# A change to a kernel

A Trainium2 kernel in raw Bass. Each change is traced through the code before it is run; then its result is given, and at the end why.

## The kernel

This version passes the check below. Parts that the changes do not touch are left out, as marked.

~~~python
from contextlib import ExitStack
import numpy as np
import concourse.bass as bass
from concourse import mybir
F32 = mybir.dt.float32
BF16 = mybir.dt.bfloat16
U32 = mybir.dt.uint32
U8 = mybir.dt.uint8
ALU = mybir.AluOpType
ACT = mybir.ActivationFunctionType
AX = mybir.AxisListType
B, L, D = 16, 128, 128
CTX = 77
SEQ = 4
TOK = SEQ * L
GROUPS = B // SEQ
DI, NS, RANK, CONV = 256, 16, 8, 4
HALF = DI // 128
HEADS, DH = 16, 8
EXPERTS, HID = 8, 512
SLICES = HID // 128
# ... lines 22 to 27 stand in the diff
    ("dt_w0", DI), ("dt_w1", DI), ("out_w0", HALF * D), ("out_w1", HALF * D),
    ("conv_w0", HALF * CONV), ("conv_w1", HALF * CONV), ("conv_b0", HALF), ("conv_b1", HALF),
    ("dt_b0", HALF), ("dt_b1", HALF), ("a_log0", HALF * NS), ("a_log1", HALF * NS),
# ... lines 31 to 44 left out
class Chain:
    def __init__(self, engine, semaphore, base=0):
        self.engine, self.semaphore, self.base, self.n = engine, semaphore, base, 0
    def mark(self, instruction):
        instruction.then_inc(self.semaphore, 1)
        self.n += 1
        return self.n
    def wait(self, n):
# ... lines 53 to 59 stand in the diff
        def sb(name, shape, dt=F32):
            return ctx.enter_context(nc.sbuf_tensor(name, shape, dt))
        semaphores = {}
        def S(name):
            if name not in semaphores:
                semaphores[name] = ctx.enter_context(nc.semaphore(name))
            return semaphores[name]
        ps = ctx.enter_context(nc.psum_tensor("ps", [128, 8, 512], F32))
        pw = sb("pw", [128, WIDTH])
        sel = sb("sel", [96, 2 * NS, 128], BF16)
        moe_in = sb("moe_in", [128, 2, EXPERTS, HID])
# ... lines 71 to 82 stand in the diff
        rs = sb("rs", [128, TOK])
        xp = sb("xp", [128, HALF, SEQ, CONV - 1 + L])
# ... lines 85 to 141 stand in the diff
        idle = sb("idle", [128, 1])
        LN_EPS = sb("ln_eps", [128, 1])
        block = ctx.enter_context(nc.Block())
        DBU = (slice(2, 4), slice(6, 8))
        NORMS = 7
        @block.sync
        def _(sp):
# ... lines 149 to 151 left out
            sp.dma_start(x_in[:, :], x_t[:, 0:TOK]).then_inc(S("x_in"), 16)
            sp.dma_start(ctx_in[:, :], ctx_t[:, 0:SEQ * CTX]).then_inc(S("ctx_in"), 16)
            with sp.Fori(1, GROUPS) as g:
                sp.wait_ge(S("x_used"), g)
                sp.dma_start(x_in[:, :], x_t[:, bass.ts(g, TOK)]).then_inc(S("x_in"), 16)
                sp.wait_ge(S("ctx_used"), g)
                sp.dma_start(ctx_in[:, :], ctx_t[:, bass.ts(g, SEQ * CTX)]).then_inc(S("ctx_in"), 16)
            sp.sem_inc(S("out_free"), 1)
            with sp.Fori(0, GROUPS) as g:
                sp.wait_ge(S("out_ready"), g + 1)
                sp.dma_start(out[:, bass.ts(g, TOK)], yout[:, :]).then_inc(S("stored"), 16)
                sp.wait_ge(S("stored"), g * 16 + 16)
                sp.sem_inc(S("out_free"), 1)
        @block.gpsimd
        def _(pool):
# ... lines 167 to 172 stand in the diff
                    pool.wait_ge(S("seeded"), turn + 1)
                    for n in range(NS):
                        pool.wait_ge(S("hc"), turn * NS + n + 1)
                        if n:
# ... lines 177 to 182 stand in the diff
                if i < NORMS:
                    nth, cth = g * NORMS + i, g * (NORMS - 2) + i - 2
                else:
                    nth, cth = g + GROUPS * NORMS, g + GROUPS * (NORMS - 2)
                if i >= 2:
                    gate()
                    pe.matmul(ps[:, 0, :], W("center"), src, start=True, stop=True).then_inc(S("centred"), 1)
                pe.wait_ge(S("squared"), nth + 1)
                pe.matmul(ps[:, 1, :], W("mean"), sq[:, :], start=True, stop=True).then_inc(S("var"), 1)
            def mamba(l, g, src):
# ... lines 193 to 197 left out
                for bank, a, n in ((4, 0, RANK), (5, RANK, 2 * NS)):
                    for h in range(HALF):
                        mm = pe.matmul(ps[0:n, bank, :], W(f"x_w{l}")[:, h * 40 + a:h * 40 + a + n], u[:, h, :],
# ... lines 201 to 216 left out
                for h in range(HALF):
                    mm = pe.matmul(ps[:, 4, :], W(f"out_w{l}")[:, h * D:(h + 1) * D], yacc[:, h, :],
                                   start=(h == 0), stop=(h == HALF - 1))
                mm.then_inc(S("mamba_out"), 1)
            def experts(l, g, src, gates_ready):
                def down(i):
# ... lines 223 to 226 left out
                    mm = pe.matmul(ps[:, 2 + e % 2, :], moe_out[:, l, e, f, :], gelu[:, i % 4, :],
                                   start=(f == 0), stop=(f == SLICES - 1))
                    mm.then_inc(S(f"down{l}"), 1)
                def spread(e):
# ... lines 231 to 234 left out
                    for j in range(SEQ):
                        mm = pe.matmul(ps[:, 4 + e % 2, j * L:(j + 1) * L],
# ... lines 237 to 249 left out
            def values(src, n, bank, w, rows):
                for j in range(SEQ):
                    mm = pe.matmul(ps[0:rows, bank, j * D:(j + 1) * D], src[:, j * rows:(j + 1) * rows], w,
                                   start=True, stop=True)
                mm.then_inc(S(n), 1)
            def attend(a, g, keys, halves):
# ... lines 256 to 316 stand in the diff
                mamba(0, g, xn[:, :])
                norm(1, g, None, None)
                pe.wait_ge(S("n1"), g + 1)
                for j in range(SEQ):
                    mm = pe.matmul(ps[:, 6, j * EXPERTS:(j + 1) * EXPERTS], xm[:, j * L:(j + 1) * L], W("gate0"),
                                   start=True, stop=True)
                mm.then_inc(S("logits0"), 1)
                pe.wait_ge(S("moe_in0"), 32)
                experts(0, g, xm[:, :], lambda: pe.wait_ge(S("gates0"), g + 1))
                norm(2, g, res[:, :], lambda: pe.wait_ge(S("res2"), g + 1))
                pe.wait_ge(S("n2"), g + 1)
                pe.matmul(ps[:, 0, :], W("xq"), x1[:, :], start=True, stop=True).then_inc(S("q_mm_x"), 1)
                pe.matmul(ps[:, 1, :], W("xk"), x1[:, :], start=True, stop=True).then_inc(S("k_mm_x"), 1)
                pe.wait_ge(S("ctx_in"), g * 16 + 16)
                pe.matmul(ps[:, 2, 0:SEQ * CTX], W("xk"), ctx_in[:, :], start=True, stop=True).then_inc(S("k_mm_x"), 1)
                values(x1[:, :], "v_mm_x", 3, W("xv"), L)
                values(ctx_in[:, :], "v_mm_x", 4, W("xv"), CTX)
# ... lines 334 to 340 stand in the diff
                values(x2[:, :], "v_mm_f", 3, W("fv"), L)
                pe.wait_ge(S("q_squared"), g + 1)
# ... lines 343 to 359 stand in the diff
                norm(5, g, res[:, :], lambda: pe.wait_ge(S("res5"), g + 1))
                pe.wait_ge(S("n5"), g + 1)
                pe.matmul(ps[:, 0, :], W("rq"), x4[:, :], start=True, stop=True)
                pe.matmul(ps[:, 1, :], W("rqs"), x4[:, :], start=True, stop=True).then_inc(S("q_mm_r"), 1)
                pe.matmul(ps[:, 2, 0:SEQ * CTX], W("rk"), ctx_in[:, :], start=True, stop=True)
                pe.matmul(ps[:, 3, 0:SEQ * CTX], W("rks"), ctx_in[:, :], start=True, stop=True).then_inc(S("k_mm_r"), 1)
# ... lines 366 to 372 stand in the diff
            for t in range(TILES):
                mm = pe.matmul(ps[:, 6, t * EXPERTS:(t + 1) * EXPERTS], x5[:, t * L:(t + 1) * L], W("gate1"),
                               start=True, stop=True)
            mm.then_inc(S("logits1"), 1)
# ... lines 377 to 382 left out
            with pe.Fori(0, GROUPS) as g:
                pe.wait_ge(S("x5_group"), g + 1)
                experts(1, g, x5g[:, :], lambda: pe.wait_ge(S("gates1"), g + 1))
                norm(7, g, res[:, :], lambda: pe.wait_ge(S("res7"), g + 1))
        @block.scalar
        def _(act):
            def norm(i, g, src, wait):
                if i < NORMS:
                    nth, cth = g * NORMS + i, g * (NORMS - 2) + i - 2
                else:
                    nth, cth = g + GROUPS * NORMS, g + GROUPS * (NORMS - 2)
                if i >= 2:
                    act.wait_ge(S("centred"), cth + 1)
                    src = ps[:, 0, :]
                else:
                    wait()
                act.activation(sq[:, :], src, ACT.Square).then_inc(S("squared"), 1)
                if i >= 2:
                    act.wait_ge(S("var"), nth + 1)
                    act.activation(rs[:, :], ps[:, 1, :], ACT.Ln, bias=LN_EPS[:, 0:1]).then_inc(S("log"), 1)
                else:
                    act.wait_ge(S("guarded"), g * 2 + i + 1)
                    act.activation(rs[:, :], rs[:, :], ACT.Ln).then_inc(S("log"), 1)
                act.wait_ge(S("log"), nth + 1)
                act.activation(rs[:, :], rs[:, :], ACT.Exp, scale=-0.5).then_inc(S("rsqrt"), 1)
            def mamba(l, g):
# ... lines 409 to 415 left out
                for m in range(HALF):
                    act.wait_ge(S("conv"), turn * HALF + m + 1)
                    act.activation(u[:, m, :], cv[:, m, :], ACT.Silu,
                                   bias=W(f"conv_b{l}")[:, m:m + 1]).then_inc(S("u_ready"), 1)
# ... lines 420 to 422 left out
                for m in range(HALF):
                    ins = act.activation(yacc[:, m, :], u[:, m, :], ACT.Copy, scale=W(f"d{l}")[:, m:m + 1])
                ins.then_inc(S("seeded"), 1)
                for m in range(HALF):
                    act.wait_ge(S("dt_mm"), turn * HALF + m + 1)
                    ins = act.activation(ab[:, m, :], ps[:, 6 + m, :], ACT.Abs, bias=W(f"dt_b{l}")[:, m:m + 1])
# ... lines 429 to 434 left out
                for n in range(NS):
                    if n >= 2:
                        act.wait_ge(S("scan"), turn * NS + n - 1)
                    for m in range(HALF):
                        ins = act.activation(dA[:, n % 2, m, :, 1:], seqs(dl[:, m, :])[:, :, 1:], ACT.Exp,
                                             scale=a_neg[:, l, m, n:n + 1])
                    ins.then_inc(S("decay"), 1)
            def experts(l, g):
                for i in range(EXPERTS * SLICES):
# ... lines 444 to 448 left out
                    if f == 3:
                        act.wait_ge(S(f"gate_spread{l}"), g * EXPERTS + e + 1)
                        if e >= 2:
                            act.wait_ge(S(f"weighted{l}"), g * EXPERTS + e - 1)
                        act.activation(gate_sb[:, e % 2, :], ps[:, 4 + e % 2, :],
                                       ACT.Copy).then_inc(S(f"gate_copied{l}"), 1)
# ... lines 455 to 479 stand in the diff
            act.activation(tmp[:, 0:1], W("temp"), ACT.Abs).then_inc(S("temp"), 1)
            act.wait_ge(S("temp"), 1)
            act.activation(tmp[:, 1:2], tmp[:, 0:1], ACT.Exp, scale=-1.0).then_inc(S("temp"), 1)
            act.wait_ge(S("temp"), 2)
            act.activation(tmp[:, 2:3], tmp[:, 1:2], ACT.Ln, bias=W("ones")[:, 0:1]).then_inc(S("temp"), 1)
            act.wait_ge(S("vector_setup"), 1)
            with act.Fori(0, GROUPS) as g:
# ... lines 487 to 489 left out
                norm(1, g, res[:, :], lambda: act.wait_ge(S("res1"), g + 1))
                act.wait_ge(S("gate_shift"), g + 1)
                act.activation(rl[:, 0:SEQ, 0:8], rl[:, 0:SEQ, 0:8], ACT.Exp).then_inc(S("gate_exp"), 1)
# ... lines 493 to 495 left out
                for i in range(4):
                    act.activation(qm[:, i, :], ps[:, 0, :], ACT.Identity, bias=bqm[:, i:i + 1],
                                   scale=W("head_mask")[:, i:i + 1]).then_inc(S("q_masked_x"), 1)
# ... lines 499 to 501 left out
                act.activation(qf[:, :], ps[:, 0, :], ACT.Identity, bias=W("fbq")).then_inc(S("q_biased"), 1)
                act.activation(sq[:, :], ps[:, 0, :], ACT.Square, bias=W("fbq")).then_inc(S("q_squared"), 1)
                act.wait_ge(S("q_norm"), g + 1)
                act.activation(rs[:, :], ps[:, 2, :], ACT.Ln).then_inc(S("q_log"), 1)
                act.wait_ge(S("q_log"), g + 1)
                act.activation(rs[:, :], rs[:, :], ACT.Exp, scale=-0.5).then_inc(S("q_rsqrt"), 1)
# ... lines 508 to 515 stand in the diff
                attend("r", g, CTX, 1, 1.0)
                norm(6, g, None, None)
            act.wait_ge(S("pick_shift"), 1)
            act.activation(r1[:, :], r1[:, :], ACT.Exp).then_inc(S("pick_exp"), 1)
# ... lines 520 to 523 left out
        def _(dve):
            def norm(i, g, src, dst, ready):
                if i < NORMS:
                    nth, cth = g * NORMS + i, g * (NORMS - 2) + i - 2
                else:
                    nth, cth = g + GROUPS * NORMS, g + GROUPS * (NORMS - 2)
                if i < 2:
                    dve.wait_ge(S("var"), nth + 1)
                    dve.tensor_scalar(rs[:, :], ps[:, 1, :], 1e-24 / D, None, ALU.max).then_inc(S("guarded"), 1)
                else:
                    src = ps[:, 0, :]
                dve.wait_ge(S("rsqrt"), nth + 1)
                dve.tensor_tensor(dst, src, rs[:, :], ALU.mult).then_inc(S(ready), 1)
            def mamba(l, g, c):
# ... lines 538 to 540 left out
                for tap in range(CONV):
                    for m in range(HALF):
                        src = xp[:, m, :, tap:tap + L]
                        dst = seqs(cv[:, m, :])
# ... lines 545 to 550 left out
                        ins = dve.scalar_tensor_tensor(dst, src, coef, dst, ALU.mult, ALU.add)
# ... lines 552 to 590 left out
                for n in range(NS):
# ... lines 592 to 597 left out
                    dve.tensor_tensor(hc[:, n % 2, :, :], hs[:, n % 2, :].rearrange("p (h t) -> p h t", h=HALF),
                                      ps[:, 1:2, :].broadcast_to([128, HALF, TOK]), ALU.mult).then_inc(S("hc"), 1)
# ... lines 600 to 603 left out
                dve.tensor_tensor(yacc[:, :, :], yacc[:, :, :], sz[:, :, :], ALU.mult).then_inc(S("gated"), 1)
            def experts(l, g, c, first):
                for e in range(EXPERTS):
                    dve.wait_ge(S(f"down{l}"), g * 32 + e * SLICES + SLICES)
                    dve.wait_ge(S(f"gate_copied{l}"), g * EXPERTS + e + 1)
                    dve.tensor_tensor(weighted, ps[:, 2 + e % 2, :], gate_sb[:, e % 2, :],
                                      ALU.mult).then_inc(S(f"weighted{l}"), 1)
                    dve.wait_ge(S(f"weighted{l}"), g * EXPERTS + e + 1)
                    ins = dve.tensor_tensor(res[:, :], weighted, first if e == 0 else res[:, :], ALU.add)
                    if e < EXPERTS - 1:
# ... lines 614 to 633 stand in the diff
                        dve.wait_ge(S(f"scores_read{a}"), g * steps + k + 1)
                        c.link(dve.tensor_reduce(top, s3, AX.X, ALU.max))
                        dve.tensor_tensor(s3, s3, top.unsqueeze(2).broadcast_to([128, 4 * per, keys]),
                                          ALU.subtract).then_inc(S(f"shifted{a}"), 1)
                    else:
                        c.link(dve.tensor_reduce(top.rearrange("p (q i) -> p q i", q=4), src, AX.X, ALU.max))
# ... lines 640 to 659 stand in the diff
                    m = c.mark(dve.max(v8[:, t, :], values[:, t, :]))
                c.wait(m)
                dve.memset(idle[:, :], 0.0)
                for t in range(tiles):
                    m = c.mark(dve.max_index(i8[:, t, :], v8[:, t, :], values[:, t, :]))
                c.wait(m)
                c.link(dve.tensor_copy(f8[:, 0:tiles, :], i8[:, 0:tiles, :]))
            c = Chain(dve, S("dve_setup"))
# ... lines 668 to 675 stand in the diff
            dve.tensor_scalar(bqm[:, :], W("head_mask"), W("xbq"), None, ALU.mult)
            dve.wait_ge(S("temp"), 3)
            c.link(dve.tensor_scalar(tmp[:, 3:4], W("temp"), 0.0, tmp[:, 2:3], ALU.max, ALU.add))
            dve.tensor_scalar(spm[:, :], W("head_mask"), tmp[:, 3:4], None, ALU.mult)
# ... lines 680 to 686 stand in the diff
                c = Chain(dve, S("dve_order"), g * DVE_LINKS)
                norm(0, g, x_in[:, :], xn[:, :], "n0")
                mamba(0, g, c)
                dve.wait_ge(S("mamba_out"), g * 2 + 1)
                dve.tensor_tensor(res[:, :], ps[:, 4, :], xn[:, :], ALU.add).then_inc(S("res1"), 1)
# ... lines 692 to 714 left out
                dve.tensor_tensor(gt[:, :, :], gt[:, :, :], t8[:, 0:SEQ, :], ALU.add).then_inc(S("gates0"), 1)
                dve.tensor_scalar(qf[:, :], x_in[:, :], 2.0, None, ALU.mult).then_inc(S("x_used"), 1)
                dve.wait_ge(S("x_used"), g + 1)
                experts(0, g, c, qf[:, :])
                norm(2, g, None, x1[:, :], "n2")
                dve.wait_ge(S("k_mm_x"), g * 2 + 1)
                dve.tensor_scalar(kt[:, :, 0:L], seqs(ps[:, 1, :]), W("xbk"), None, ALU.add)
# ... lines 722 to 757 stand in the diff
                                         W("fbrs").unsqueeze(1).broadcast_to([128, SEQ, 17]), ALU.add))
                c.mark(dve.tensor_reduce(r1[:, 0:SEQ], rl[:, 0:SEQ, 0:ROUTED], AX.X, ALU.max))
                c.link(dve.tensor_reduce(r2[:, 0:SEQ], rl[:, 0:SEQ, ROUTED:], AX.X, ALU.max))
# ... lines 761 to 775 left out
                c.link(dve.tensor_tensor(rl[:, 0:SEQ, ROUTED:], rl[:, 0:SEQ, ROUTED:],
                                         r2[:, SEQ:2 * SEQ].unsqueeze(2).broadcast_to([128, SEQ, SHARED]), ALU.mult))
                w0, w1 = rl[:, 0:SEQ, ROUTED], rl[:, 0:SEQ, ROUTED + 1]
# ... lines 779 to 787 stand in the diff
                norm(4, g, None, x3[:, :], "n4")
                mamba(1, g, c)
                dve.wait_ge(S("mamba_out"), g * 2 + 2)
                dve.tensor_tensor(res[:, :], ps[:, 4, :], x3[:, :], ALU.add).then_inc(S("res5"), 1)
# ... lines 792 to 804 left out
                dve.wait_ge(S("k_mm_r"), g + 1)
                ka = qt[:, 0:SEQ * CTX].rearrange("p (s t) -> p s t", s=SEQ)
# ... lines 807 to 814 stand in the diff
                norm(6, g, None, x5[:, bass.ts(g, TOK)], "n6")
                dve.wait_ge(S("n6"), g + 1)
# ... lines 817 to 821 left out
            dve.tensor_tensor(r1[:, :], v8[:, :, 1], v8[:, :, 0], ALU.subtract).then_inc(S("pick_shift"), 1)
            iota = W("iota").unsqueeze(1).broadcast_to([128, TILES, EXPERTS])
            for k in range(2):
                ins = dve.tensor_tensor(oh[:, :, k, :].rearrange("p e t -> p t e"),
                                        f8[:, :, k:k + 1].broadcast_to([128, TILES, EXPERTS]), iota, ALU.is_equal)
            ins.then_inc(S("picked"), 1)
# ... lines 828 to 837 left out
            for k, dst in ((0, gt_all), (1, t8)):
                done = c.mark(dve.tensor_tensor(dst[:, :, :], rank[:, :, k, :].rearrange("p e t -> p t e"),
# ... lines 840 to 877 left out
def kernel(**inputs):
# ... lines 879 to 884 left out
    def halves(m):
# ... lines 886 to 889 left out
    def rows(m):
# ... lines 891 to 931 left out
    args = [nc.dram_tensor(n, arrays[n].shape, _mybir.dt.from_np(arrays[n].dtype), kind="ExternalInput").ap()
            for n in _ORDER]
    args.append(nc.dram_tensor("out", (D, B * L), F32, kind="ExternalOutput").ap())
# ... lines 935 to 937 left out
~~~

## The check

Each version is built for the chip and then run in the instruction-level simulator with its race detector on. The run must end, and the outputs must be finite and agree with the reference within bounds. A version can fail by a data race, a semaphore race, a deadlock, NaN or inf, wrong values, a read of memory that it has not written, or a refusal by the build. The simulator fills memory that was never written with NaN and refuses most reads of bytes that still belong to an earlier tile. The race detector takes semaphore waits and drains, with what follows from them, as order. Queue order serves between TensorE's matmuls and transposes, except in the row-tile case below; on another engine it does not order a compute instruction's write after an earlier compute instruction's read, whatever the distance. It also counts as data races, when nothing orders them, two engines on one PSUM bank and 32-partition quadrant, reads included; two matmuls from different row tiles of one tiling mode into one bank and quadrant; and two Pool instructions in which different Q7 cores both read or both write the same 16 partitions, the cores being counted from each operand's start partition. A wait on an engine's compute instruction covers its earlier compute instructions. Most reads of SBUF or PSUM bytes last written under another tensor's name are refused, padding included.

## Change 1, to the kernel above

~~~diff
--- before.py
+++ after.py
@@ -22,6 +22,7 @@
 CAPACITY = 640
 TILES = B
 ROUTED, SHARED = 15, 2
+VALUES_AT = 32
 NEG = float(np.finfo(np.float32).min)
 PARAMS = [
     ("in_w0", 2 * DI), ("in_w1", 2 * DI), ("x_w0", HALF * 40), ("x_w1", HALF * 40),
@@ -53,7 +54,7 @@
         self.engine.wait_ge(self.semaphore, self.base + n)
     def link(self, instruction):
         self.wait(self.mark(instruction))
-DVE_LINKS = 113
+DVE_LINKS = 96
 DVE_LINKS_2 = 7
 def decoder_kernel(nc, x_t, ctx_t, params, selectors, w_in, w_out, mask, out):
     with ExitStack() as ctx:
@@ -71,12 +72,8 @@
         moe_out = sb("moe_out", [128, 2, EXPERTS, SLICES, D])
         x_in = sb("x_in", [128, TOK])
         ctx_in = sb("ctx_in", [128, SEQ * CTX])
-        xn = sb("xn", [128, TOK])
-        x1 = sb("x1", [128, TOK])
-        x2 = sb("x2", [128, TOK])
-        x3 = sb("x3", [128, TOK])
-        x4 = sb("x4", [128, TOK])
-        xm = x4
+        xn = x1 = x3 = sb("odd_result", [128, TOK])
+        xm = x2 = x4 = sb("even_result", [128, TOK])
         x5 = sb("x5", [128, B * L])
         res = sb("res", [128, TOK])
         sq = sb("sq", [128, TOK])
@@ -85,57 +82,70 @@
         shared = sb("shared", [128, 6 * HALF * TOK])
         sz, cv, u, dl, dtu, yacc = (
             shared[:, i * HALF * TOK:(i + 1) * HALF * TOK].rearrange("p (h t) -> p h t", h=HALF) for i in range(6))
-        dtl = sb("dtl", [RANK, TOK])
         bcs = sb("bcs", [96, TOK], BF16)
         bc_hi = sb("bc_hi", [32, TOK], BF16)
-        bc_r = sb("bc_r", [32, TOK])
+        bc_r, dtl = sq[0:32, :], rs[0:RANK, :]
         a_neg = sb("a_neg", [128, 2, HALF, NS])
         dA = sb("dA", [128, 2, HALF, SEQ, L])
-        arena = sb("arena", [128, 8192])
+        arena = sb("arena", [128, 4096])
         def part(a, n):
             return arena[:, a:a + n]
         ab = part(0, 1024).rearrange("p (h t) -> p h t", h=HALF)
         u1 = part(1024, 1024).rearrange("p (h t) -> p h t", h=HALF)
         lb = part(2048, 1024).rearrange("p (h t) -> p h t", h=HALF)
         rb = part(3072, 1024).rearrange("p (h t) -> p h t", h=HALF)
-        hs = part(4096, 2048).rearrange("p (s n) -> p s n", s=2)
-        hc = part(6144, 2048).rearrange("p (s h t) -> p s h t", s=2, h=HALF)
+        hs = part(0, 2048).rearrange("p (s n) -> p s n", s=2)
+        hc = part(2048, 2048).rearrange("p (s h t) -> p s h t", s=2, h=HALF)
         gelu = part(0, 2048).rearrange("p (s t) -> p s t", s=4)
         gate_sb = part(2048, 1024).rearrange("p (s t) -> p s t", s=2)
         weighted = part(3072, 512)
-        sc = part(0, 4096).rearrange("p (s n) -> p s n", s=2)
-        pr = part(4096, 4096).rearrange("p (s n) -> p s n", s=2)
+        pr = part(0, 4096).rearrange("p (s n) -> p s n", s=2)
         qm = shared[:, 0:4 * TOK].rearrange("p (i t) -> p i t", i=4)
         pt = shared[:, 2048:3584].rearrange("p (s a b) -> p s a b", s=3, a=4)
         qf, qt, hT = shared[:, 3584:4096], shared[:, 4096:4608], shared[:, 4608:5120]
         kt = shared[:, 5120:5120 + SEQ * (L + CTX)].rearrange("p (s t) -> p s t", s=SEQ)
-        va = sb("va", [128, SEQ, HEADS, DH + 1])
-        vb = sb("vb", [CTX, SEQ, HEADS, DH + 1])
+        vp = sb("vp", [128, VALUES_AT + 2 * SEQ * HEADS * 64 + 24])
+        vp_heads = vp[:, VALUES_AT:VALUES_AT + 2 * SEQ * HEADS * 64].rearrange("p (n s h c) -> p n s h c",
+                                                                               n=2, s=SEQ, h=HEADS)
         mx = sb("mx", [128, HEADS])
-        rec = sb("rec", [128, HEADS])
-        ot = sb("ot", [128, SEQ, D])
+        heads = sb("heads", [128, 2, 2 * L])
+        den = sb("den", [128, L])
+        rec = sb("rec", [128, L])
+        keep_row = sb("keep_row", [128, L])
         bqm = sb("bqm", [128, 4])
         spm = sb("spm", [128, 4])
         tmp = sb("tmp", [128, 4])
         mask8 = sb("mask8", [128, CTX], U8)
         mneg = sb("mneg", [128, CTX])
         keep = sb("keep", [128, 1])
-        rl = sb("rl", [128, TILES, ROUTED + SHARED])
+        rl = sb("rl", [128, SEQ, ROUTED + SHARED])
         r1 = sb("r1", [128, TILES])
         r2 = sb("r2", [128, TILES])
-        v8 = sb("v8", [128, TILES, 8])
+        v8, gt_all = (heads[:, i, 0:TILES * 8].rearrange("p (t e) -> p t e", e=8) for i in range(2))
         i8 = sb("i8", [128, TILES, 8], U32)
-        f8 = sb("f8", [128, TILES, 8])
-        t8 = sb("t8", [128, TILES, 8])
+        f8, t8 = (b[:, :].rearrange("p (t e) -> p t e", e=8) for b in (rec, den))
         gt = sb("gt", [128, SEQ, EXPERTS])
-        gt_all = sb("gt_all", [128, TILES, EXPERTS])
-        oh = part(5120, 256).rearrange("p (e k t) -> p e k t", e=EXPERTS, k=2)
-        tot = part(5376, 256).rearrange("p (e k t) -> p e k t", e=EXPERTS, k=2)
-        rank = part(5632, 256).rearrange("p (e k t) -> p e k t", e=EXPERTS, k=2)
+        oh = part(0, 256).rearrange("p (e k t) -> p e k t", e=EXPERTS, k=2)
+        tot = part(256, 256).rearrange("p (e k t) -> p e k t", e=EXPERTS, k=2)
+        rank = part(512, 256).rearrange("p (e k t) -> p e k t", e=EXPERTS, k=2)
         x5g, yout = x1, x2
         def W(name):
             a, b = COLUMN[name]
             return pw[:, a:b]
+        def head_values(n, j, rows):
+            return vp_heads[0:rows, n, j, :, 24:24 + DH]
+        def value_window(n, j, head, rows):
+            quad, i = divmod(head, 4)
+            at = VALUES_AT + ((n * SEQ + j) * HEADS + head) * 64 + 24 - 8 * i
+            if quad % 2:
+                at -= 32
+            return vp[0:rows, at:at + 64]
+        def held(quad):
+            at = 64 * (quad // 2)
+            odd = quad % 2
+            return (slice(at + 32 * odd, at + 32 * odd + 32), slice(at + 32 - 32 * odd, at + 64 - 32 * odd),
+                    slice(odd * L, (odd + 1) * L))
+        PHASE = {"x": 0, "f": 1, "r": 2}
         def seqs(ap, width=L):
             return ap.rearrange("p (s t) -> p s t", s=SEQ)
         ident = W("ident")
@@ -167,6 +177,25 @@
             for l in range(2):
                 pool.dma_start(moe_in[:, l, :, :], w_in[:, l, :, :]).then_inc(S(f"moe_in{l}"), 16)
                 pool.dma_start(moe_out[:, l, :, :, :], w_out[:, l, :, :, :]).then_inc(S(f"moe_in{l}"), 16)
+            def head_rows(a, g):
+                for j in range(SEQ):
+                    nth = (g * 3 + PHASE[a]) * SEQ + j
+                    now = slice(j * L, (j + 1) * L)
+                    pool.wait_ge(S("sums_inverse"), nth + 1)
+                    for quad in range(4):
+                        top, bottom, cols = held(quad)
+                        rows = slice(32 * quad, 32 * quad + 32)
+                        ins = pool.tensor_tensor(hT[rows, now], heads[top, j % 2, cols], rec[rows, :], ALU.mult)
+                    if a == "f":
+                        ins.then_inc(S("head_done"), 1)
+                        continue
+                    ins.then_inc(S("head_over_sum"), 1)
+                    pool.wait_ge(S("head_over_sum"), g * 2 * SEQ + (SEQ if a == "r" else 0) + j + 1)
+                    if a == "x":
+                        pool.tensor_tensor(res[:, now], hT[:, now], x1[:, now], ALU.add).then_inc(S("head_done"), 1)
+                    else:
+                        pool.tensor_tensor(hT[:, now], hT[:, now], keep_row[:, :],
+                                           ALU.mult).then_inc(S("head_done"), 1)
             with pool.Fori(0, GROUPS) as g:
                 for l in range(2):
                     turn = g * 2 + l
@@ -177,6 +206,8 @@
                             pool.wait_ge(S("summed"), turn * NS + n)
                         pool.tensor_tensor(yacc[:, :, :], yacc[:, :, :], hc[:, n % 2, :, :],
                                            ALU.add).then_inc(S("summed"), 1)
+                    for a in ("x", "f") if l == 0 else ("r",):
+                        head_rows(a, g)
         @block.tensor
         def _(pe):
             def norm(i, g, src, gate):
@@ -256,61 +287,63 @@
                 steps = SEQ * halves
                 per = 4 // halves
                 width = 512 // per
-                def scores(k):
+                parts = {"x": ((0, 0, L), (1, L, CTX)), "f": ((0, 0, L),), "r": ((1, 0, CTX),)}[a]
+                blocks = [(k, q, n, at, rows) for k in range(steps) for q in range(per) for n, at, rows in parts]
+                per_step = per * len(parts)
+                base = g * steps * per_step
+                def scores(k, i):
                     j, half = divmod(k, halves)
-                    if k:
+                    if k and i == 0:
                         pe.wait_ge(S("scores_readr" if a == "r" else f"shifted{a}"), g * steps + k)
+                    for quad in range(4):
+                        p = slice(32 * quad, 32 * quad + 32)
+                        mm = pe.matmul(ps[:, quad, i * width:i * width + keys],
+                                       qm[p, half * per + i, j * L:(j + 1) * L], kt[p, j, 0:keys],
+                                       start=True, stop=True)
+                    if i == per - 1:
+                        mm.then_inc(S(f"scores{a}"), 1)
+                def turn(b):
+                    k, q, n, at, rows = blocks[b]
+                    if b % per_step in (0, per_step // 2):
+                        pe.wait_ge(S(f"probs{a}"), g * steps * 2 + 2 * k + 1 + (b % per_step > 0))
+                    if b >= 3:
+                        pe.wait_ge(S(f"turned{a}"), base + b - 2)
+                    for quad in range(4):
+                        c = (quad * per + q) * keys + at
+                        mm = pe.transpose(ps[0:rows, 4 + b % 3, quad * 128:(quad + 1) * 128],
+                                          pr[:, k % 2, c:c + rows], ident)
+                    mm.then_inc(S(f"turn{a}"), 1)
+                def product(b):
+                    k, q, n, at, rows = blocks[b]
+                    j, half = divmod(k, halves)
+                    i = half * per + q
+                    pe.wait_ge(S(f"turned{a}"), base + b + 1)
+                    if j and b % (halves * per_step) == 0:
+                        pe.wait_ge(S("heads"), (g * 3 + PHASE[a]) * SEQ + j)
+                    for quad in range(4):
+                        at = 64 * (quad // 2)
+                        mm = pe.matmul(ps[at:at + 64, 7, (quad % 2) * L:(quad % 2 + 1) * L],
+                                       value_window(n, j, 4 * quad + i, rows), pt[0:rows, b % 3, quad, :],
+                                       start=(i == 0 and n == parts[0][0] and quad % 2 == 0),
+                                       stop=(i == 3 and n == parts[-1][0] and quad % 2 == 1))
+                    mm.then_inc(S(f"product{a}"), 1)
+                for k in range(2):
                     for i in range(per):
-                        for quad in range(4):
-                            p = slice(32 * quad, 32 * quad + 32)
-                            mm = pe.matmul(ps[:, quad, i * width:i * width + keys],
-                                           qm[p, half * per + i, j * L:(j + 1) * L], kt[p, j, 0:keys],
-                                           start=True, stop=True)
-                    mm.then_inc(S(f"scores{a}"), 1)
-                parts = [("a", 0, min(keys, 128))] + ([("b", 128, keys - 128)] if keys > 128 else [])
-                if a == "r":
-                    parts = [("b", 0, CTX)]
-                blocks = per * len(parts)
-                turn = 0
-                scores(0)
-                for k in range(steps):
-                    j, half = divmod(k, halves)
-                    if k + 1 < steps:
-                        scores(k + 1)
-                    pe.wait_ge(S(f"probs{a}"), g * steps + k + 1)
-                    made = []
-                    for q in range(per):
-                        for name, at, rows in parts:
-                            if turn >= 3:
-                                pe.wait_ge(S(f"turned{a}"), g * steps * blocks + turn - 2)
-                            for quad in range(4):
-                                c = (quad * per + q) * keys + at
-                                mm = pe.transpose(ps[0:rows, 4 + turn % 3, quad * 128:(quad + 1) * 128],
-                                                  pr[:, k % 2, c:c + rows], ident)
-                            mm.then_inc(S(f"turn{a}"), 1)
-                            made.append((q, name, rows, turn))
-                            turn += 1
-                        if q:
-                            product(a, g, j, half, per, parts, made, q - 1, steps, blocks, k)
-                    product(a, g, j, half, per, parts, made, per - 1, steps, blocks, k)
-                    if half == halves - 1:
-                        pe.wait_ge(S(f"normed{a}"), g * SEQ + j + 1)
-                        pe.transpose(ps[:, 7, 256:256 + L], ot[:, j, :], ident).then_inc(S(f"head_out{a}"), 1)
-            def product(a, g, j, half, per, parts, made, q, steps, blocks, k):
-                mine = [m for m in made if m[0] == q]
-                pe.wait_ge(S(f"turned{a}"), g * steps * blocks + mine[-1][3] + 1)
-                if q == 0 and half == 0 and j:
-                    pe.wait_ge(S({"x": "res3", "f": "h_ready", "r": "r_ready"}[a]), g * SEQ + j)
-                for quad in range(4):
-                    head = 4 * quad + half * per + q
-                    for n, (_, name, rows, t) in enumerate(mine):
-                        v = va if name == "a" else vb
-                        mm = pe.matmul(ps[:, 7, head * (DH + 1):(head + 1) * (DH + 1)],
-                                       pt[0:rows, t % 3, quad, :], v[0:rows, j, head, :],
-                                       start=(n == 0), stop=(n == len(mine) - 1))
-                mm.then_inc(S(f"product{a}"), 1)
+                        scores(k, i)
+                for b in range(len(blocks) + 2):
+                    if b < len(blocks):
+                        turn(b)
+                    if b >= 2:
+                        product(b - 2)
+                    k, w = divmod(b, per_step)
+                    if w >= 2 and k + 2 < steps:
+                        for i in range(per // 2):
+                            scores(k + 2, (w - 2) * per // 2 + i)
             pe.wait_ge(S("params_in"), 16)
             pe.wait_ge(S("sel_in"), 16)
+            pe.wait_ge(S("keep"), 1)
+            pe.matmul(ps[:, 7, 0:L], keep[:, 0:1].to_broadcast([128, 128]), ident,
+                      start=True, stop=True).then_inc(S("keep_spread"), 1)
             with pe.Fori(0, GROUPS) as g:
                 norm(0, g, None, None)
                 pe.wait_ge(S("n0"), g + 1)
@@ -334,7 +367,7 @@
                 pe.wait_ge(S("qkv_x"), g + 1)
                 pe.wait_ge(S("q_masked_x"), g * 4 + 4)
                 attend("x", g, L + CTX, 2)
-                norm(3, g, res[:, :], lambda: pe.wait_ge(S("res3"), g * SEQ + SEQ))
+                norm(3, g, res[:, :], lambda: pe.wait_ge(S("head_done"), (g * 3 + 0) * SEQ + SEQ))
                 pe.wait_ge(S("n3"), g + 1)
                 pe.matmul(ps[:, 0, :], W("fq"), x2[:, :], start=True, stop=True).then_inc(S("q_mm_f"), 1)
                 pe.matmul(ps[:, 1, :], W("fk"), x2[:, :], start=True, stop=True).then_inc(S("k_mm_f"), 1)
@@ -343,17 +376,18 @@
                 pe.matmul(ps[:, 2, :], W("head_ones"), sq[:, :], start=True, stop=True).then_inc(S("q_norm"), 1)
                 pe.wait_ge(S("qkv_f"), g + 1)
                 attend("f", g, L, 1)
-                pe.wait_ge(S("h_ready"), g * SEQ + SEQ)
+                pe.wait_ge(S("head_done"), (g * 3 + 1) * SEQ + SEQ)
                 for j in range(SEQ):
                     mm = pe.matmul(ps[:, 6, j * 17:(j + 1) * 17], hT[:, j * L:(j + 1) * L], W("frs"),
                                    start=True, stop=True)
                 mm.then_inc(S("logits_f"), 1)
-                pe.wait_ge(S("scaled_f"), g + 1)
+                pe.wait_ge(S("gates_f"), g + 1)
                 for j in range(SEQ):
-                    mm = pe.transpose(ps[:, 5, j * L:(j + 1) * L], qm[:, j, 0:L], ident)
-                mm.then_inc(S("scaled_turned"), 1)
-                pe.wait_ge(S("scaled_copied"), g + 1)
-                pe.matmul(ps[:, 4, :], W("fp"), hT[:, :], start=True, stop=True).then_inc(S("proj_f"), 1)
+                    mm = pe.matmul(ps[:, 5, j * L:(j + 1) * L], r1[:, j:j + 1].to_broadcast([128, 128]), ident,
+                                   start=True, stop=True)
+                mm.then_inc(S("gates_f_spread"), 1)
+                pe.wait_ge(S("gated_f"), g + 1)
+                pe.matmul(ps[:, 4, :], W("fp"), qt[:, :], start=True, stop=True).then_inc(S("proj_f"), 1)
                 norm(4, g, res[:, :], lambda: pe.wait_ge(S("res4"), g + 1))
                 pe.wait_ge(S("n4"), g + 1)
                 mamba(1, g, x3[:, :])
@@ -366,7 +400,7 @@
                 values(ctx_in[:, :], "ctx_used", 4, W("rv"), CTX)
                 pe.wait_ge(S("qkv_r"), g + 1)
                 attend("r", g, CTX, 1)
-                pe.wait_ge(S("r_ready"), g * SEQ + SEQ)
+                pe.wait_ge(S("head_done"), (g * 3 + 2) * SEQ + SEQ)
                 pe.matmul(ps[:, 4, :], W("ro"), hT[:, :], start=True, stop=True).then_inc(S("proj_r"), 1)
                 norm(6, g, res[:, :], lambda: pe.wait_ge(S("res6"), g + 1))
             pe.wait_ge(S("n6"), GROUPS)
@@ -455,25 +489,46 @@
             def attend(a, g, keys, halves, scale):
                 steps = SEQ * halves
                 per = 4 // halves
-                parts = 2 if keys > 128 else 1
-                blocks = per * parts
-                turn = 0
-                for k in range(steps):
-                    act.wait_ge(S(f"shifted{a}"), g * steps + k + 1)
-                    if k >= 2:
-                        act.wait_ge(S(f"turn{a}"), g * steps * blocks + (k - 1) * blocks)
-                    act.activation(pr[:, k % 2, 0:4 * per * keys], sc[:, k % 2, 0:4 * per * keys], ACT.Exp,
-                                   scale=scale).then_inc(S(f"probs{a}"), 1)
-                    for q in range(per):
-                        for p in range(parts):
-                            rows = (128 if p == 0 else keys - 128) if keys >= 128 else keys
-                            act.wait_ge(S(f"turn{a}"), g * steps * blocks + turn + 1)
-                            if turn >= 3:
-                                act.wait_ge(S(f"product{a}"), g * steps * per + (turn - 3) // parts + 1)
-                            act.activation(pt[0:rows, turn % 3, :, :],
-                                           ps[0:rows, 4 + turn % 3, :].rearrange("p (a b) -> p a b", a=4),
-                                           ACT.Copy).then_inc(S(f"turned{a}"), 1)
-                            turn += 1
+                parts = {"x": (L, CTX), "f": (L,), "r": (CTX,)}[a]
+                blocks = [(k, rows) for k in range(steps) for q in range(per) for rows in parts]
+                per_step = per * len(parts)
+                base = g * steps * per_step
+                def exps(k, part):
+                    if part == 0:
+                        act.wait_ge(S(f"shifted{a}"), g * steps + k + 1)
+                    s = pr[:, k % 2, 0:4 * per * keys].rearrange("p (q i) -> p q i", q=4)
+                    s = s[:, :, part * per // 2 * keys:(part + 1) * per // 2 * keys]
+                    act.activation(s, s, ACT.Exp, scale=scale).then_inc(S(f"probs{a}"), 1)
+                exps(0, 0)
+                exps(0, 1)
+                for b in range(len(blocks) + 2):
+                    if b < len(blocks):
+                        rows = blocks[b][1]
+                        act.wait_ge(S(f"turn{a}"), base + b + 1)
+                        if b >= 3:
+                            act.wait_ge(S(f"product{a}"), base + b - 2)
+                        act.activation(pt[0:rows, b % 3, :, :],
+                                       ps[0:rows, 4 + b % 3, :].rearrange("p (a b) -> p a b", a=4),
+                                       ACT.Copy).then_inc(S(f"turned{a}"), 1)
+                    k, w = divmod(b, per_step)
+                    if w == 1 and k % halves == 0 and k:
+                        j = k // halves - 1
+                        act.wait_ge(S(f"product{a}"), base + k * per_step)
+                        if j >= 2:
+                            act.wait_ge(S("head_done"), (g * 3 + PHASE[a]) * SEQ + j - 1)
+                        act.activation(heads[:, j % 2, :], ps[:, 7, 0:2 * L], ACT.Copy).then_inc(S("heads"), 1)
+                    if w == (3 if k < steps else 1) and k % halves == 0 and k:
+                        j = k // halves - 1
+                        nth = (g * 3 + PHASE[a]) * SEQ + j
+                        act.wait_ge(S("heads"), nth + 1)
+                        if j:
+                            act.wait_ge(S("sums_inverse"), nth)
+                        for quad in range(4):
+                            top, bottom, cols = held(quad)
+                            ins = act.activation(den[32 * quad:32 * quad + 32, :], heads[bottom, j % 2, cols], ACT.Copy)
+                        ins.then_inc(S("sums"), 1)
+                    if w in (1, 2) and k + 1 < steps:
+                        exps(k + 1, w - 1)
             act.wait_ge(S("params_in"), 16)
             for l in range(2):
                 act.activation(a_neg[:, l, :, :].rearrange("p h n -> p (h n)"), W(f"a_log{l}"), ACT.Exp).then_inc(S("a_exp"), 1)
@@ -508,8 +563,6 @@
                 attend("f", g, L, 1, DH ** -0.5)
                 act.wait_ge(S("f_shift"), g + 1)
                 act.activation(rl[:, 0:SEQ, :], rl[:, 0:SEQ, :], ACT.Exp).then_inc(S("f_exp"), 1)
-                act.wait_ge(S("scaled_turned"), g + 1)
-                act.activation(hT[:, :], ps[:, 5, :], ACT.Copy).then_inc(S("scaled_copied"), 1)
                 norm(4, g, None, None)
                 mamba(1, g)
                 norm(5, g, None, None)
@@ -614,20 +667,20 @@
                         c.link(ins)
                     else:
                         ins.then_inc(S("res2" if l == 0 else "res7"), 1)
-            def attend(a, g, keys, halves, c, done):
+            def attend(a, g, keys, halves, c):
                 steps = SEQ * halves
                 per = 4 // halves
                 width = 512 // per
+                per_step = 4
                 for k in range(steps):
-                    j, half = divmod(k, halves)
                     n = 4 * per * keys
-                    s = sc[:, k % 2, 0:n].rearrange("p (q i t) -> p q i t", q=4, i=per)
+                    s = pr[:, k % 2, 0:n].rearrange("p (q i t) -> p q i t", q=4, i=per)
                     src = ps[:, 0:4, :].rearrange("p q (i t) -> p q i t", i=per)[:, :, :, 0:keys]
-                    s3 = sc[:, k % 2, 0:n].rearrange("p (h t) -> p h t", t=keys)
+                    s3 = pr[:, k % 2, 0:n].rearrange("p (h t) -> p h t", t=keys)
                     top = mx[:, 0:4 * per]
                     dve.wait_ge(S(f"scores{a}"), g * steps + k + 1)
                     if k >= 2:
-                        dve.wait_ge(S(f"probs{a}"), g * steps + k - 1)
+                        dve.wait_ge(S(f"turn{a}"), (g * steps + k - 1) * per_step)
                     if a == "r":
                         dve.tensor_tensor(s, src, mneg[:, :].unsqueeze(1).unsqueeze(1).broadcast_to([128, 4, per, keys]),
                                           ALU.add).then_inc(S(f"scores_read{a}"), 1)
@@ -640,20 +693,16 @@
                         ins = dve.tensor_tensor(s, src, top.rearrange("p (q i) -> p q i", q=4).unsqueeze(3)
                                                 .broadcast_to([128, 4, per, keys]), ALU.subtract)
                         ins.then_inc(S(f"shifted{a}"), 1)
-                    if half == 0 and k:
-                        finish(a, g, j - 1, halves, per, steps, c, done)
-                finish(a, g, SEQ - 1, halves, per, steps, c, done)
-            def finish(a, g, j, halves, per, steps, c, done):
-                dve.wait_ge(S(f"product{a}"), g * steps * per + (j + 1) * halves * per)
-                prod = ps[:, 7, 0:HEADS * (DH + 1)].rearrange("p (h d) -> p h d", d=DH + 1)
-                c.link(dve.reciprocal(rec[:, :], prod[:, :, DH]))
-                if a == "r":
-                    c.link(dve.tensor_scalar(rec[:, :], rec[:, :], keep[:, 0:1], None, ALU.mult))
-                dve.tensor_tensor(ot[:, j, :].rearrange("p (h d) -> p h d", d=DH), prod[:, :, 0:DH],
-                                  rec[:, :].unsqueeze(2).broadcast_to([128, HEADS, DH]),
-                                  ALU.mult).then_inc(S(f"normed{a}"), 1)
-                dve.wait_ge(S(f"head_out{a}"), g * SEQ + j + 1)
-                done(j)
+                    if k > halves and (k - 1) % halves == 0:
+                        inverse(a, g, (k - 1) // halves - 1)
+                for j in range(((steps - 2) // halves if steps > 2 else 0), SEQ):
+                    inverse(a, g, j)
+            def inverse(a, g, j):
+                nth = (g * 3 + PHASE[a]) * SEQ + j
+                dve.wait_ge(S("sums"), nth + 1)
+                if j:
+                    dve.wait_ge(S("head_done"), nth)
+                dve.reciprocal(rec[:, :], den[:, :]).then_inc(S("sums_inverse"), 1)
             def top_two(tiles, c, values):
                 dve.memset(idle[:, :], 0.0)
                 for t in range(tiles):
@@ -668,8 +717,9 @@
             dve.memset(LN_EPS[:, :], 1e-5)
             dve.memset(xp[:, :, :, 0:CONV - 1], 0.0)
             dve.memset(dA[:, :, :, :, 0:1], 0.0)
-            dve.memset(va[:, :, :, DH:DH + 1], 1.0)
-            dve.memset(vb[:, :, :, DH:DH + 1], 1.0)
+            c.link(dve.memset(vp[:, :], 0.0))
+            dve.memset(vp[:, VALUES_AT - 8:VALUES_AT], 1.0)
+            dve.memset(vp_heads[:, :, :, :, 56:64].rearrange("p n s h c -> p (n s h) c"), 1.0)
             dve.wait_ge(S("params_in"), 16)
             dve.wait_ge(S("a_exp"), 2)
             dve.tensor_scalar(a_neg[:, :, :, :], a_neg[:, :, :, :], -1.0, None, ALU.mult)
@@ -680,7 +730,9 @@
             dve.wait_ge(S("mask_in"), 16)
             c.link(dve.tensor_copy(mneg[:, :], mask8[:, :]))
             c.link(dve.tensor_reduce(keep[:, :], mneg[:, :], AX.X, ALU.min))
-            dve.tensor_scalar(keep[:, :], keep[:, :], -1.0, 1.0, ALU.mult, ALU.add)
+            dve.tensor_scalar(keep[:, :], keep[:, :], -1.0, 1.0, ALU.mult, ALU.add).then_inc(S("keep"), 1)
+            dve.wait_ge(S("keep_spread"), 1)
+            dve.tensor_copy(keep_row[:, :], ps[:, 7, 0:L])
             dve.tensor_scalar(mneg[:, :], mneg[:, :], NEG, None, ALU.mult).then_inc(S("vector_setup"), 1)
             dve.wait_ge(S("vector_setup"), 1)
             with dve.Fori(0, GROUPS) as g:
@@ -722,36 +774,29 @@
                 dve.wait_ge(S("k_mm_x"), g * 2 + 2)
                 dve.tensor_scalar(kt[:, :, L:L + CTX], ps[:, 2, 0:SEQ * CTX].rearrange("p (s t) -> p s t", s=SEQ),
                                   W("xbk"), None, ALU.add)
-                def value(bank, rows, dst, bias):
+                def value(bank, rows, n, bias):
                     b = W(bias)[0:rows, :].rearrange("p (h d) -> p h d", d=DH)
                     for j in range(SEQ):
-                        ins = dve.tensor_tensor(dst[0:rows, j, :, 0:DH],
+                        ins = dve.tensor_tensor(head_values(n, j, rows),
                                                 ps[0:rows, bank, j * D:(j + 1) * D].rearrange("p (h d) -> p h d", d=DH),
                                                 b, ALU.add)
                     return ins
                 dve.wait_ge(S("v_mm_x"), g * 2 + 1)
-                value(3, L, va, "xbv")
+                value(3, L, 0, "xbv")
                 dve.wait_ge(S("v_mm_x"), g * 2 + 2)
-                value(4, CTX, vb, "xbv").then_inc(S("qkv_x"), 1)
-                def residual_x(j):
-                    dve.tensor_tensor(res[:, j * L:(j + 1) * L], ps[:, 7, 256:256 + L], x1[:, j * L:(j + 1) * L],
-                                      ALU.add).then_inc(S("res3"), 1)
-                attend("x", g, L + CTX, 2, c, residual_x)
+                value(4, CTX, 1, "xbv").then_inc(S("qkv_x"), 1)
+                attend("x", g, L + CTX, 2, c)
                 norm(3, g, None, x2[:, :], "n3")
                 dve.wait_ge(S("k_mm_f"), g + 1)
                 dve.tensor_scalar(kt[:, :, 0:L], seqs(ps[:, 1, :]), W("fbk"), None, ALU.add)
                 dve.wait_ge(S("v_mm_f"), g + 1)
-                value(3, L, va, "fbv")
+                value(3, L, 0, "fbv")
                 dve.wait_ge(S("q_rsqrt"), g + 1)
                 c.link(dve.tensor_tensor(qt[:, :], qf[:, :], rs[:, :], ALU.mult))
                 for i in range(4):
                     ins = dve.tensor_scalar(qm[:, i, :], qt[:, :], W("qe"), spm[:, i:i + 1], ALU.add, ALU.mult)
                 ins.then_inc(S("qkv_f"), 1)
-                def keep_head(sem):
-                    def done(j):
-                        dve.tensor_copy(hT[:, j * L:(j + 1) * L], ps[:, 7, 256:256 + L]).then_inc(S(sem), 1)
-                    return done
-                attend("f", g, L, 1, c, keep_head("h_ready"))
+                attend("f", g, L, 1, c)
                 dve.wait_ge(S("logits_f"), g + 1)
                 lg = rl[:, 0:SEQ, :]
                 c.link(dve.tensor_tensor(lg, ps[:, 6, 0:SEQ * 17].rearrange("p (s e) -> p s e", s=SEQ),
@@ -779,9 +824,9 @@
                 c.mark(dve.tensor_tensor(r2[:, 0:SEQ], w0, w1, ALU.add))
                 c.link(dve.scalar_tensor_tensor(r1[:, 0:SEQ], r1[:, 0:SEQ], 6.0, w1, ALU.mult, ALU.mult))
                 c.link(dve.scalar_tensor_tensor(r2[:, 0:SEQ], r2[:, 0:SEQ], 2.0, w0, ALU.mult, ALU.mult))
-                c.link(dve.tensor_tensor(r1[:, 0:SEQ], r1[:, 0:SEQ], r2[:, 0:SEQ], ALU.add))
-                dve.tensor_tensor(qm[:, :, 0:L], ot[:, :, :], r1[:, 0:SEQ].unsqueeze(2).broadcast_to([128, SEQ, L]),
-                                  ALU.mult).then_inc(S("scaled_f"), 1)
+                dve.tensor_tensor(r1[:, 0:SEQ], r1[:, 0:SEQ], r2[:, 0:SEQ], ALU.add).then_inc(S("gates_f"), 1)
+                dve.wait_ge(S("gates_f_spread"), g + 1)
+                dve.tensor_tensor(qt[:, :], hT[:, :], ps[:, 5, :], ALU.mult).then_inc(S("gated_f"), 1)
                 dve.wait_ge(S("proj_f"), g + 1)
                 dve.scalar_tensor_tensor(res[:, :], ps[:, 4, :], W("fbp"), x2[:, :], ALU.add,
                                          ALU.add).then_inc(S("res4"), 1)
@@ -807,8 +852,8 @@
                 kb = sq[:, 0:SEQ * CTX].rearrange("p (s t) -> p s t", s=SEQ)
                 rope(2, CTX, "rbk", "rbks", ka, kb, kt[:, :, 0:CTX])
                 dve.wait_ge(S("ctx_used"), g + 1)
-                value(4, CTX, vb, "rbv").then_inc(S("qkv_r"), 1)
-                attend("r", g, CTX, 1, c, keep_head("r_ready"))
+                value(4, CTX, 1, "rbv").then_inc(S("qkv_r"), 1)
+                attend("r", g, CTX, 1, c)
                 dve.wait_ge(S("proj_r"), g + 1)
                 dve.scalar_tensor_tensor(res[:, :], ps[:, 4, :], W("rbo"), x4[:, :], ALU.add,
                                          ALU.add).then_inc(S("res6"), 1)
~~~

### Trace

1. The diff, in order.
- `DVE_LINKS` 113 to 96; `VALUES_AT`.
- `xn`/`x1`/`x3` share one buffer, and `xm`/`x2`/`x4` another.
- `bc_r` goes into `sq`, `dtl` into `rs`. The arena is halved, and `hs`/`hc` lie over `ab`..`rb`. `sc` is gone, so softmax runs in place in `pr`.
- `vp` replaces `va`/`vb`; new `heads`, `den`, `keep_row`. `v8`, `gt_all`, `f8`, `t8` alias `heads`, `rec`, `den`; `rl` shrinks.
- Pool gains `head_rows`. PE `attend` is repipelined, with bank 7 in 64-partition halves. ACT `attend` gains `exps`, `heads`, `sums`. DVE `finish` becomes `inverse`.
- `keep_spread` uses bank 7, `gates_f_spread` bank 5.

2. Link count. `finish` gave 4 links for x, 4 for f, and 8 for r. The `r1` add was one more. That is 17, and 113 - 17 = 96, so the base `g * DVE_LINKS` still matches.

3. Does a value window pick up a neighbour? A slot is 64 wide, with values at 24..31 and ones at 56..63. Even quad, i=0: the window is 24..87, giving values at row 0 and ones at row 32; the next values start at 88. i=3: 0..63, values at row 24, ones at row 56. Odd quad, i=0: -8..55, the previous ones at row 0 and values at row 32. i=3: -32..31, ones at 24, values at 56; the previous values end at -33. `held` matches: even top at..at+31, odd top at+32..at+63, and top always equals rows 32*quad. `c.link(dve.memset(vp...))` orders the zeros before the ones. The largest window stays inside 8248 columns.

4. Accumulation in bank 7. `start` is true at i=0, first n, quads 0 and 2. The Trainium skill's PSUM page says `first_mm` clears the whole bank over the quadrants written. Quad 0 clears partitions 0-63; quad 1 then finds clear bits in columns 128..255 and overwrites. Quad 2 clears 64-127 only. Every later i and n adds. For r, `parts[0][0]` is 1, so the start still fires. The row tile is full height for 128 and 77 rows, so no different row tiles meet here. Scores keep one row tile per bank.

5. PE/ACT/DVE counts. `per_step` is 4 for all three. `turn(b)` waits probs 2k+1 or 2k+2; for x, w=0,1 is q=0, the half that `exps(k,0)` made; for f, q=0,1. Bank 4+b%3 is reused after turned b-2, and `pt` after product b-2. `scores(k+2,i)`: x gives i=0 at w=2 and 1 at w=3; f gives 0,1 then 2,3. It waits shifted k+2, so banks 0-3 have been read. DVE at k>=2 waits `turn` (k-1)*4, the last transpose of step k-2, before rewriting that `pr` slot.

6. Deadlock? f: DVE runs step 2, then `inverse(0)`, needing `sums` from ACT at b=7. ACT before that needs `exps(2)` at b=5,6, hence shifted 3, already given by step 2. PE at b=6 needs shifted 3 as well. Then `inverse(1)` after step 3 needs b=11, whose `exps(3)` needs shifted 4, given. x: `inverse(0)` after step 3, sums at b=11, `exps(3)` needs shifted 4, given. Middle trip: x `inverse(1)` after step 5, sums at b=19, exps(5) given. Tail: range(3,4) for x, range(2,4) for f and r; ACT at b=len+1 has w=1 and k=steps and does both copies. ACT `heads` j=3 waits head_done 2, which needs `inverse(1)`, already run. No cycle appears.

7. Bank 7 read against PE. ACT waits product base+4k at b=4k+1, and PE has issued product 4k-1 by then. PE's product(4k) waits `heads` +j. The first j of a phase follows the earlier phase's `head_done` on PE.

8. `heads`, `den`, `rec` reuse. `heads[j%2]` waits head_done j-1, whose chain goes through sums_inverse and sums, so ACT's own earlier reads are covered too. `den` waits sums_inverse nth; `rec` waits head_done nth. Aliased `v8`, `f8`, `t8` are DVE work, separated from ACT's later writes by shifted waits and from pool reads by PE's head_done.

9. Pool cores. A quad instruction starts at 32q, so core 0 serves 32-47 in quad 1 while core 2 serves them in a full-width add. The skill's GPSIMD page says consecutive Pool instructions are no barrier. `pool.wait_ge(S("head_over_sum"), ...)` separates them: x counts g*8+j+1, r g*8+4+j+1. The next j waits sums_inverse, and DVE had waited head_done. The f rows touch disjoint partitions. Entering x, the last `yacc` add must be waited on by `gated`; that wait is in omitted lines.

10. DVE write after its own read. `mx`: for x and f, scores(k) waits shifted k. For r it waits only `scores_readr`, so does the reduce at k overwrite `mx` under subtract k-1? The wait on `scores_read` k+1 follows add k, and a wait covers earlier instructions of that engine.

11. Activations. `x1` overwrites `xn` after res1; `x2` overwrites `xm` after experts; `x3` overwrites `x1` after the pool residual; `x4` overwrites `x2` after res4. Every last reader precedes, through PE and ACT chains. In `mamba(0)`, `bc_r` and `dtl` live between `n0` and the next Square, which waits `res1`.

12. `hs`/`hc` over the softplus parts: DVE would read `lb`, `rb` and later write `hc`. The scan waits `decay`, which ACT issues after `dl`; the exact `dl` wait is left out. `pr` over `weighted`: PE waits `res2` before n2, then scores. `oh`, `tot`, `rank` at 0..767 precede gelu through `x5_group`.

13. Gates and keep. `keep` broadcast times `ident` gives keep[n] on every row; PE waits `keep` and params first, DVE waits `keep_spread`. `r1` likewise gives the token gate over bank 5; `qt = hT * gate` equals the old scaled and transposed product. PE waits `gated_f`. Pool touches only SBUF.

14. `rl` now has 4 tiles. All printed uses are 0:SEQ; the final `top_two` argument is left out. Space: -6144 -4096 -16384 +32992 -4608 +448 -2048 +2048 +1024 -816 -2048 = +368 B; the total cannot be formed, as `WIDTH` is not shown.

15. Weighing. No fault followed from printed lines. The riskiest new access is Pool's full-width residual after quad-start writes of `hT`; the `head_over_sum` wait closes it. Doubt remains over the omitted lines. The forecast is that the version should pass.

Verdict before the run: it passes the check (chance of passing: 79 in 100).

### Result

The version passed the check.

## Why change 1 passed

A near version failed with a data race:

~~~text
RaceCondition: Serialization hazard (Pool instruction with Q7 core 2 reading SBUF partitions 32-47 then Pool instruction with Q7 core 0 reading SBUF partitions 32-47): the earlier instruction is Pool instruction #34 and engine Pool is only synchronized with Pool instructions through #33 when the current instruction issues; two Q7 cores both reading, or both writing, the same 16 SBUF partitions at the same time can corrupt data and hang the Pool engine (seen on trn2 hardware). Make the Pool engine wait for the earlier instruction's completion before it issues the current one.
Earlier instruction:
[cut]
~~~

From that version to this one:

~~~diff
--- before.py
+++ after.py
@@ -182,9 +182,4 @@
                     nth = (g * 3 + PHASE[a]) * SEQ + j
                     now = slice(j * L, (j + 1) * L)
-                    pool.wait_ge(S("heads"), nth + 1)
-                    for quad in range(4):
-                        top, bottom, cols = held(quad)
-                        mm = pool.tensor_copy(den[32 * quad:32 * quad + 32, :], heads[bottom, j % 2, cols])
-                    mm.then_inc(S("sums"), 1)
                     pool.wait_ge(S("sums_inverse"), nth + 1)
                     for quad in range(4):
@@ -523,4 +518,14 @@
                             act.wait_ge(S("head_done"), (g * 3 + PHASE[a]) * SEQ + j - 1)
                         act.activation(heads[:, j % 2, :], ps[:, 7, 0:2 * L], ACT.Copy).then_inc(S("heads"), 1)
+                    if w == (3 if k < steps else 1) and k % halves == 0 and k:
+                        j = k // halves - 1
+                        nth = (g * 3 + PHASE[a]) * SEQ + j
+                        act.wait_ge(S("heads"), nth + 1)
+                        if j:
+                            act.wait_ge(S("sums_inverse"), nth)
+                        for quad in range(4):
+                            top, bottom, cols = held(quad)
+                            ins = act.activation(den[32 * quad:32 * quad + 32, :], heads[bottom, j % 2, cols], ACT.Copy)
+                        ins.then_inc(S("sums"), 1)
                     if w in (1, 2) and k + 1 < steps:
                         exps(k + 1, w - 1)
@@ -694,5 +699,8 @@
                     inverse(a, g, j)
             def inverse(a, g, j):
-                dve.wait_ge(S("sums"), (g * 3 + PHASE[a]) * SEQ + j + 1)
+                nth = (g * 3 + PHASE[a]) * SEQ + j
+                dve.wait_ge(S("sums"), nth + 1)
+                if j:
+                    dve.wait_ge(S("head_done"), nth)
                 dve.reciprocal(rec[:, :], den[:, :]).then_inc(S("sums_inverse"), 1)
             def top_two(tiles, c, values):
~~~

The change could most easily break in Pool's `head_rows`. Under x and r, each `j` ends with an add or multiply over all 128 partitions, where core 2 serves 32-47. The next `j` then starts instructions at `32 * quad`, where core 0 serves 32-47.

The message names that direction: core 2 reading 32-47, then core 0 reading them. It states the rule that decides the case: Pool must wait for the earlier instruction. The Trainium skill's GPSIMD page agrees that consecutive Pool instructions are no barrier.

The near version had Pool wait only `pool.wait_ge(S("heads"), nth + 1)` before `pool.tensor_copy(den[...], heads[bottom, j % 2, cols])`. ACT's `heads` increment waits `head_done` only for `j >= 2`, and then only up to item j-2. So it never covered the full-width instruction of `j - 1`. The likely pair is the residual add of `j = 0` and quad 0's copy of `heads[32:64]` at `j = 1`, since the instructions themselves are cut.

Here ACT makes those copies. Pool's first quad multiply follows `pool.wait_ge(S("sums_inverse"), nth + 1)`, and for every `j` above 0 DVE gives that only after `dve.wait_ge(S("head_done"), nth)`. Within one `j`, the `head_over_sum` wait orders the quads before the full-width instruction.

On a chip. No chip run of this version is shown, and a pass in the simulator leaves that open.

The trace in hindsight. The forecast was right. Step 9 decided it: it found the core mismatch, recounted `head_over_sum` as `g*8+j+1` and `g*8+4+j+1`, and closed the return to quads with "The next j waits sums_inverse, and DVE had waited head_done". Step 15 ranked the within-`j` direction as riskiest, while the near version broke in the direction from one `j` to the next.

The 17 links (4 + 4 + 8 + 1), the window bounds and the +368 B recount correctly.

Step 9's entry after the last `yacc` add, step 12's `dl` and `decay` waits and its `x5_group` order, and step 14's `top_two` argument rested on left-out lines. The pass settles these doubts for the checker only, along with whether the total fits.

To carry over. When Pool work split into 32-partition pieces alternates with full-width Pool instructions, check both directions, including the next loop trip, for a wait chain that covers the last Pool instruction.
